# A change to a kernel

A Trainium2 kernel in Tile. Each change is traced through the code before it is run; then its result is given, and at the end why.

## The inputs

From the reference program:

~~~python
kernel_name = 'mk_conv_preact_d4_conv_nhwc128_9ff2d5'
~~~

The reference program's inputs, by name, type and shape:

~~~text
x: float32 [1, 256, 256, 128]
L0_conv_ln_gamma: float32 [128]
L0_conv_ln_beta: float32 [128]
L0_conv_Wq: float32 [128, 128]
L0_conv_Wk: float32 [128, 128]
L0_conv_Wv: float32 [128, 128]
L0_conv_Wb: float32 [128, 4]
L0_conv_Wg: float32 [128, 128]
L0_conv_Wout: float32 [128, 128]
L1_conv_w_in: float32 [512, 128]
L1_conv_conv_w: float32 [256, 1, 3, 3]
L1_conv_conv_b: float32 [256]
L1_conv_x_proj_w: float32 [4, 40, 256]
L1_conv_dt_w: float32 [4, 256, 8]
L1_conv_dt_b: float32 [4, 256]
L1_conv_A_logs: float32 [1024, 16]
L1_conv_Ds: float32 [1024]
L1_conv_ln_w: float32 [256]
L1_conv_ln_b: float32 [256]
L1_conv_w_out: float32 [128, 256]
L2_conv_fw0: float32 [128, 128, 32, 2]
L2_conv_fw1: float32 [128, 128, 32, 2]
L2_conv_w1: float32 [128, 512]
L2_conv_b1: float32 [512]
L2_conv_w2: float32 [512, 128]
L2_conv_b2: float32 [128]
L3_conv_Wf: float32 [128, 128]
L3_conv_bf: float32 [128]
L3_conv_Wi: float32 [128, 128]
L3_conv_bi: float32 [128]
L3_conv_Wd: float32 [128, 128]
L3_conv_bd: float32 [128]
L3_conv_A_real: float32 [64, 7, 7]
L3_conv_A_imag: float32 [64, 7, 7]
L3_conv_B_real: float32 [64, 7, 7]
L3_conv_B_imag: float32 [64, 7, 7]
~~~

## The kernel

This version passes the check below. Parts that the changes do not touch are left out, as marked.

~~~python
from contextlib import ExitStack
import numpy as np
import concourse.bacc as bacc
import concourse.bass as bass
import concourse.tile as tile
from concourse import mybir
from concourse.bass_utils import run_bass_kernel_spmd
F32 = mybir.dt.float32
AF = mybir.ActivationFunctionType
ALU = mybir.AluOpType
AX = mybir.AxisListType
PSUM = bass.MemoryType.PSUM
DRAM = bass.MemoryType.DRAM
P = 128
S = 256
NPOS = S * S
CH = 512
NCH = NPOS // CH
GN_EPS = 1e-5
LN_EPS = 1e-5
EXP_LN = "natural_log_exp_and_others"
class Ctx:
    def __init__(self, tc, t, pool):
        self.tc, self.nc, self.t = tc, tc.nc, t
        nc = self.nc
        self.ident = load(nc, pool, t["c_ident"], "ident")
        self.avg128 = load(nc, pool, t["c_avg128"], "avg128")
        self.gavg = load(nc, pool, t["c_gavg"], "gavg")
        self.ones = pool.tile([P, P], F32, name="ones")
        nc.vector.memset(self.ones, 1.0)
        self.eps = pool.tile([P, 1], F32, name="eps")
        nc.vector.memset(self.eps, 1e-5)
        self.stats = [pool.tile([P, NCH, 6], F32, name=f"stats{i}") for i in range(2)]
        self.pool = pool
def load(nc, pool, src, name):
    to = pool.tile(list(src.shape), F32, name=name)
    nc.sync.dma_start(to, src)
    return to
def group_norm_coef(c, stats, name):
    nc = c.nc
    ab = c.pool.tile([P, 2], F32, name=f"ab_{name}")
    with c.tc.tile_pool(name=f"gn_{name}", bufs=1) as sb, c.tc.tile_pool(
        name=f"gnp_{name}", bufs=1, space=PSUM
    ) as ps:
        mv = sb.tile([P, 2], F32, name="gn_mv")
        nc.vector.bn_aggr(mv, stats)
        mean = ps.tile([P, 1], F32, name="gn_mean")
        nc.tensor.matmul(mean, c.gavg, mv[:, 0:1], start=True, stop=True)
        off = sb.tile([P, 1], F32, name="gn_off")
        nc.vector.tensor_tensor(off, mv[:, 0:1], mean, ALU.subtract)
        part = sb.tile([P, 1], F32, name="gn_part")
        nc.vector.scalar_tensor_tensor(part, off, off, mv[:, 1:2], ALU.mult, ALU.add)
        var = ps.tile([P, 1], F32, name="gn_var")
        nc.tensor.matmul(var, c.gavg, part, start=True, stop=True)
        sd = sb.tile([P, 1], F32, name="gn_sd")
        nc.scalar.activation(sd, var, AF.Sqrt, bias=c.eps)
# ... lines 57 to 59 left out
def stream_stats(c, x, stats):
    with c.tc.tile_pool(name="xs", bufs=4) as sb:
        for b in range(NPOS // 2048):
            xt = sb.tile([P, 2048], F32, name="xs_t")
            c.nc.sync.dma_start(xt, x[:, bass.ts(b, 2048)])
            for j in range(4):
                c.nc.vector.bn_stats(stats[:, 4 * b + j, :], xt[:, bass.ts(j, CH)])
def layer0(c, x, x1, ab, stats):
    tc, nc, t = c.tc, c.nc, c.t
    BL = 2048
    NB = NPOS // BL
    NH = 4
    with ExitStack() as ctx:
        dram = ctx.enter_context(tc.tile_pool(name="l0_dram", bufs=1, space=DRAM))
        wp = ctx.enter_context(tc.tile_pool(name="l0_w", bufs=1))
        zs = dram.tile([P, NPOS], F32, name="l0_z")
        bs = dram.tile([NH, S, S], F32, name="l0_bias")
# ... lines 77 to 81 left out
        with ExitStack() as a:
            io = a.enter_context(tc.tile_pool(name="l0a_io", bufs=3))
            wk = a.enter_context(tc.tile_pool(name="l0a_wk", bufs=2))
            ps = a.enter_context(tc.tile_pool(name="l0a_ps", bufs=2, space=PSUM))
            for b in range(NB):
                sl = bass.ts(b, BL)
                xt = io.tile([P, BL], F32, name="l0a_x")
                nc.sync.dma_start(xt, x[:, sl])
                nc.vector.tensor_scalar(xt, xt, ab[:, 0:1], ab[:, 1:2], ALU.mult, ALU.add)
                d = wk.tile([P, BL], F32, name="l0a_d")
                var = ps.tile([P, CH], F32, name="l0a_var")
                for j in range(4):
                    cs = bass.ts(j, CH)
                    dp = ps.tile([P, CH], F32, name="l0a_dp")
                    nc.tensor.matmul(dp, cent, xt[:, cs], start=True, stop=True)
                    nc.vector.tensor_copy(d[:, cs], dp)
                    sq = wk.tile([P, CH], F32, name="l0a_sq")
# ... lines 99 to 102 left out
                rs = wk.tile([P, CH], F32, name="l0a_rs")
                nc.scalar.activation(rs, var, AF.Sqrt, bias=c.eps)
                nc.vector.reciprocal(rs, rs)
                bias = wk.tile([NH, BL], F32, name="l0a_bias")
                for j in range(4):
                    cs = bass.ts(j, CH)
                    r = slice(32 * j, 32 * j + 1)
                    bc = ps.tile([P, CH], F32, name="l0a_bc")
# ... lines 111 to 113 left out
                    bp = ps.tile([NH, CH], F32, name="l0a_bp")
# ... lines 115 to 118 left out
        with ExitStack() as a:
            one = a.enter_context(tc.tile_pool(name="l0b_one", bufs=1))
            io = a.enter_context(tc.tile_pool(name="l0b_io", bufs=2))
            wk = a.enter_context(tc.tile_pool(name="l0b_wk", bufs=2))
            ps_s = a.enter_context(tc.tile_pool(name="l0b_s", bufs=1, space=PSUM))
            ps_1 = a.enter_context(tc.tile_pool(name="l0b_1", bufs=1, space=PSUM))
            bias = one.tile([P, NH, 2, S], F32, name="l0b_bias")
# ... lines 126 to 129 left out
            for b in range(NB):
                sl = bass.ts(b, BL)
                z = io.tile([P, BL], F32, name="l0b_z")
                nc.sync.dma_start(z, zs[:, sl])
                xt = io.tile([P, BL], F32, name="l0b_x")
                nc.sync.dma_start(xt, x[:, sl])
                q = wk.tile([P, BL], F32, name="l0b_q")
                k = wk.tile([P, BL], F32, name="l0b_k")
                g = wk.tile([P, BL], F32, name="l0b_g")
                v = wk.tile([P, 16, P], F32, name="l0b_v")
                for j in range(4):
                    cs = bass.ts(j, CH)
                    mm = ps_1.tile([P, CH], F32, name="l0b_mm")
                    nc.tensor.matmul(mm, w["g"], z[:, cs], start=True, stop=True)
                    nc.scalar.activation(g[:, cs], mm, AF.Sigmoid)
                for j in range(4):
                    cs = bass.ts(j, CH)
                    mm = ps_1.tile([P, CH], F32, name="l0b_mm")
                    nc.tensor.matmul(mm, w["q"], z[:, cs], start=True, stop=True)
                    nc.scalar.activation(q[:, cs], mm, AF.Copy, scale=float(1.0 / np.sqrt(32)))
                    mm = ps_1.tile([P, CH], F32, name="l0b_mm")
                    nc.tensor.matmul(mm, w["k"], z[:, cs], start=True, stop=True)
                    nc.vector.tensor_copy(k[:, cs], mm)
                    mm = ps_1.tile([P, 4, P], F32, name="l0b_mm")
# ... lines 154 to 158 left out
                for r in range(8):
                    rows = bass.ts(r, S)
                    if r % 2 == 0:
                        gated = wk.tile([P, CH], F32, name="l0b_gated")
                    sc = ps_s.tile([P, NH, 2, S], F32, name="l0b_sc")
# ... lines 164 to 173 left out
                    e = wk.tile([P, 2 * NH, S], F32, name="l0b_e")
# ... lines 175 to 177 left out
                    top = wk.tile([P, 2 * NH], F32, name="l0b_top")
                    nc.vector.tensor_reduce(top, e, AX.X, ALU.max, negate=True)
                    den = wk.tile([P, 2 * NH], F32, name="l0b_den")
# ... lines 181 to 188 left out
                    op = ps_1.tile([P, S], F32, name="l0b_op")
                    at = []
                    for kt in range(2):
                        tp = ps_1.tile([P, NH, 2, P], F32, name="l0b_tp")
# ... lines 193 to 197 left out
                        ts_ = wk.tile([P, NH, S], F32, name=f"l0b_at{kt}")
# ... lines 199 to 210 left out
                    if r % 2 == 1:
                        j = r // 2
                        cs = bass.ts(j, CH)
                        mm = ps_1.tile([P, CH], F32, name="l0b_mm")
# ... lines 215 to 218 left out
def conv_block(c, x1, ab, xc, xct):
    tc, nc, t = c.tc, c.nc, c.t
    R = 32
    with ExitStack() as a:
        one = a.enter_context(tc.tile_pool(name="l1a_one", bufs=1))
        xp_ = a.enter_context(tc.tile_pool(name="l1a_x", bufs=1))
        wk = a.enter_context(tc.tile_pool(name="l1a_wk", bufs=2))
        ps = a.enter_context(tc.tile_pool(name="l1a_ps", bufs=4, space=PSUM))
        win = one.tile([P, 256], F32, name="l1a_win")
        nc.sync.dma_start(win, t["l1_win"][:, 0:256])
        taps = one.tile([P, 9, 256], F32, name="l1a_taps")
# ... lines 230 to 232 left out
        for b in range(S // R):
            h0 = b * R
            lo, hi = max(h0 - 1, 0), min(h0 + R + 1, S)
            xp = xp_.tile([P, R + 2, S + 2], F32, name="l1a_xp")
# ... lines 237 to 242 left out
            nc.sync.dma_start(inner, x1[:, lo * S : hi * S].rearrange("p (h w) -> p h w", w=S))
            nc.vector.tensor_scalar(inner, inner, ab[:, 0:1], ab[:, 1:2], ALU.mult, ALU.add)
            for dh in range(2):
                ds_ = slice(dh * P, dh * P + P)
                o = wk.tile([P, R, S], F32, name="l1a_o")
                for r in range(0, R, 2):
                    mm = ps.tile([P, 2, S], F32, name="l1a_mm")
                    for tap in range(9):
# ... lines 251 to 257 left out
                        )
                    nc.scalar.activation(o[:, r : r + 2], mm, AF.Silu, bias=cb[:, dh : dh + 1])
                nc.sync.dma_start(xc[ds_, h0 * S : (h0 + R) * S], o.rearrange("p h w -> p (h w)"))
                ot = wk.tile([P, S, R], F32, name="l1a_ot")
                nc.gpsimd.tensor_copy(ot, o.rearrange("p h w -> p w h"))
                nc.sync.dma_start(
                    xct[ds_].rearrange("p (w h) -> p w h", h=S)[:, :, h0 : h0 + R], ot
                )
def scan_pass(c, k, src, prev, dst, w):
    tc, nc = c.tc, c.nc
    rev = k >= 2
    BL = 1024
    NB = src.shape[1] // BL
    NJ = BL // CH
    G = 4
    with ExitStack() as a:
        st = a.enter_context(tc.tile_pool(name=f"l1b_st{k}", bufs=1))
        io = a.enter_context(tc.tile_pool(name=f"l1b_io{k}", bufs=2))
        bcp = a.enter_context(tc.tile_pool(name=f"l1b_bc{k}", bufs=3))
        wk = a.enter_context(tc.tile_pool(name=f"l1b_wk{k}", bufs=2))
        dram = a.enter_context(tc.tile_pool(name=f"l1b_dr{k}", bufs=3, space=DRAM))
        ps2 = a.enter_context(tc.tile_pool(name=f"l1b_p2{k}", bufs=2, space=PSUM))
        ps1 = a.enter_context(tc.tile_pool(name=f"l1b_p1{k}", bufs=1, space=PSUM))
        state = st.tile([P, 2, 16], F32, name="l1b_state")
        nc.vector.memset(state, 0.0)
        for b in range(NB - 1, -1, -1) if rev else range(NB):
            sl = bass.ts(b, BL)
            xc = io.tile([P, 2, BL], F32, name="l1b_xc")
            nc.sync.dma_start(xc, src[:, sl].rearrange("(h p) t -> p h t", p=P))
            yo = io.tile([P, 2, BL], F32, name="l1b_yo")
            if rev:
                nc.sync.dma_start(yo, prev[:, sl].rearrange("(h p) t -> p h t", p=P))
            xd = io.tile([40, BL], F32, name="l1b_xd")
            for j in range(NJ):
                cs = bass.ts(j, CH)
                mm = ps2.tile([P, CH], F32, name="l1b_mm")
                for dh in range(2):
                    nc.tensor.matmul(
                        mm[:40], w["xproj"][:, dh, k, :], xc[:, dh, cs], start=dh == 0, stop=dh == 1
                    )
                nc.scalar.copy(xd[:, cs], mm[:40])
            bc = dram.tile([32, BL], F32, name="l1b_bc")
            nc.sync.dma_start(bc, xd[8:40])
            for j in range(NJ - 1, -1, -1) if rev else range(NJ):
                cs = bass.ts(j, CH)
                delta, du, y = [], [], []
                for dh in range(2):
                    mm = ps2.tile([P, CH], F32, name="l1b_mm")
                    nc.tensor.matmul(
                        mm, w["dt"][:, k, dh * P : dh * P + P], xd[0:8, cs], start=True, stop=True
                    )
                    big = wk.tile([P, CH], F32, name="l1b_big")
                    tail = wk.tile([P, CH], F32, name="l1b_tail")
                    dtb = w["dtb"][:, k, dh : dh + 1]
                    nc.scalar.activation(tail, mm, AF.Abs, bias=dtb)
                    nc.scalar.activation(big, mm, AF.Relu, bias=dtb)
                    nc.scalar.activation(tail, tail, AF.Exp, scale=-1.0)
                    nc.scalar.activation(tail, tail, AF.Ln, bias=1.0)
                    dl = wk.tile([P, CH], F32, name=f"l1b_dl{dh}")
                    nc.gpsimd.tensor_tensor(dl, big, tail, ALU.add)
                    u = ps1.tile([P, CH], F32, name=f"l1b_du{dh}")
                    nc.vector.tensor_tensor(u, dl, xc[:, dh, cs], ALU.mult)
                    yp = ps1.tile([P, CH], F32, name=f"l1b_y{dh}")
                    if rev:
                        nc.tensor.matmul(yp, c.ident, yo[:, dh, cs], start=True, stop=False)
                    else:
                        nc.tensor.matmul(yp, w["dsum"][:, k, dh], xc[:, dh, cs], start=True, stop=False)
                    delta.append(dl)
                    du.append(u)
                    y.append(yp)
                for n0 in range(0, 16, G):
                    bb = bcp.tile([P, G, CH], F32, name="l1b_bb")
                    nc.sync.dma_start(bb, bc[n0 : n0 + G, cs][None].to_broadcast([P, G, CH]))
                    cc = bcp.tile([P, G, CH], F32, name="l1b_cc")
                    nc.sync.dma_start(cc, bc[16 + n0 : 16 + n0 + G, cs][None].to_broadcast([P, G, CH]))
                    for dh in range(2):
                        db = wk.tile([P, G, CH], F32, name="l1b_db", bufs=3)
                        nc.vector.tensor_tensor(
                            db, bb, du[dh][:, None, :].to_broadcast([P, G, CH]), ALU.mult
                        )
                        h = wk.tile([P, G, CH], F32, name="l1b_h", bufs=3)
                        for i in range(G):
                            n = n0 + i
                            da = ps2.tile([P, CH], F32, name="l1b_da")
                            nc.scalar.activation(da, delta[dh], AF.Exp, scale=w["A"][:, k, dh, n : n + 1])
                            h_, a_, d_ = h[:, i], da[:, :], db[:, i]
                            if rev:
                                h_, a_, d_ = h_[:, ::-1], a_[:, ::-1], d_[:, ::-1]
                            nc.vector.tensor_tensor_scan(
                                h_, a_, d_, state[:, dh, n : n + 1], ALU.mult, ALU.add
                            )
                        nc.scalar.copy(state[:, dh, n0 : n0 + G], h[:, :, 0 if rev else CH - 1])
                        hc = wk.tile([P, G, CH], F32, name="l1b_hc")
                        nc.gpsimd.tensor_tensor(hc, h, cc, ALU.mult)
                        for i in range(G):
                            nc.tensor.matmul(
                                y[dh], c.ident, hc[:, i], start=False, stop=n0 + i == 15
                            )
                for dh in range(2):
                    nc.scalar.copy(yo[:, dh, cs], y[dh])
            nc.sync.dma_start(dst[:, sl].rearrange("(h p) t -> p h t", p=P), yo)
def scan_weights(c, pool):
    nc, t = c.nc, c.t
    w = {
        "xproj": load(nc, pool, t["l1_xproj"], "l1_xproj"),
        "dt": load(nc, pool, t["l1_dtw"], "l1_dtw"),
        "dtb": load(nc, pool, t["l1_dtb"], "l1_dtb"),
        "A": load(nc, pool, t["l1_alog"], "l1_A"),
    }
    nc.scalar.activation(w["A"], w["A"], AF.Exp)
    nc.vector.tensor_scalar(w["A"], w["A"], -1.0, None, ALU.mult)
    ds_ = load(nc, pool, t["l1_ds"], "l1_ds")
    both = pool.tile([P, 2, 2], F32, name="l1_both")
    nc.vector.tensor_tensor(both, ds_[:, 0:2], ds_[:, 2:4], ALU.add)
    w["dsum"] = pool.tile([P, 2, 2, P], F32, name="l1_dsum")
    for k in range(2):
        for dh in range(2):
            nc.vector.tensor_scalar(w["dsum"][:, k, dh], c.ident, both[:, k, dh : dh + 1], None, ALU.mult)
    return w
def scan_end(c, x1, ab, y02, y13, x2p, stats):
    tc, nc, t = c.tc, c.nc, c.t
    R, BL = 32, 2048
    with ExitStack() as a:
        one = a.enter_context(tc.tile_pool(name="l1c_one", bufs=1))
        big = a.enter_context(tc.tile_pool(name="l1c_big", bufs=3))
        io = a.enter_context(tc.tile_pool(name="l1c_io", bufs=2))
        wk = a.enter_context(tc.tile_pool(name="l1c_wk", bufs=2))
        ps2 = a.enter_context(tc.tile_pool(name="l1c_p2", bufs=2, space=PSUM))
        ps1 = a.enter_context(tc.tile_pool(name="l1c_p1", bufs=1, space=PSUM))
        wz = one.tile([P, 256], F32, name="l1c_wz")
        nc.sync.dma_start(wz, t["l1_win"][:, 256:512])
        wo = load(nc, one, t["l1_wout"], "l1c_wo")
        lnw = load(nc, one, t["l1_lnw"], "l1c_lnw")
        lnb = load(nc, one, t["l1_lnb"], "l1c_lnb")
        avg = load(nc, one, t["c_avg256"], "l1c_avg")
        for hb in range(S // R):
            yt = []
            for dh in range(2):
                ytd = big.tile([P, S, R], F32, name="l1c_yt")
# ... lines 397 to 401 left out
            for rb in range(R // 8):
                b = hb * (R // 8) + rb
                sl = bass.ts(b, BL)
                y = io.tile([P, 2, BL], F32, name="l1c_y")
                nc.sync.dma_start(y, y02[:, sl].rearrange("(h p) t -> p h t", p=P))
                xt = io.tile([P, BL], F32, name="l1c_x")
                nc.sync.dma_start(xt, x1[:, sl])
                xn = wk.tile([P, BL], F32, name="l1c_xn", bufs=1)
                nc.vector.tensor_scalar(xn, xt, ab[:, 0:1], ab[:, 1:2], ALU.mult, ALU.add)
                sz = wk.tile([P, 2, BL], F32, name="l1c_sz", bufs=1)
                for dh in range(2):
# ... lines 413 to 416 left out
                    for j in range(4):
                        mm = ps2.tile([P, CH], F32, name="l1c_mm")
# ... lines 419 to 422 left out
                var = ps1.tile([P, CH], F32, name="l1c_var")
                for j in range(4):
                    cs = bass.ts(j, CH)
                    mean = ps1.tile([P, CH], F32, name="l1c_mean")
                    for dh in range(2):
                        nc.tensor.matmul(mean, avg, y[:, dh, cs], start=dh == 0, stop=dh == 1)
                    for dh in range(2):
                        nc.vector.tensor_tensor(y[:, dh, cs], y[:, dh, cs], mean, ALU.subtract)
                        sq = wk.tile([P, CH], F32, name="l1c_sq")
# ... lines 432 to 435 left out
                rs = wk.tile([P, CH], F32, name="l1c_rs")
                nc.scalar.activation(rs, var, AF.Sqrt, bias=c.eps)
                nc.vector.reciprocal(rs, rs)
                for j in range(4):
                    cs = bass.ts(j, CH)
                    r = slice(32 * j, 32 * j + 1)
                    bc = ps1.tile([P, CH], F32, name="l1c_bc")
                    nc.tensor.matmul(bc, c.ones[r], rs[r], start=True, stop=True)
                    out = ps1.tile([P, CH], F32, name="l1c_out")
                    for dh in range(2):
                        yc = y[:, dh, cs]
                        nc.vector.tensor_tensor(yc, yc, bc, ALU.mult)
                        nc.scalar.activation(
                            yc, yc, AF.Identity, scale=lnw[:, dh : dh + 1], bias=lnb[:, dh : dh + 1]
                        )
                        nc.gpsimd.tensor_tensor(yc, yc, sz[:, dh, cs], ALU.mult)
                        nc.tensor.matmul(out, wo[:, dh], yc, start=dh == 0, stop=dh == 1)
                    x2 = wk.tile([P, CH], F32, name="l1c_x2")
                    nc.vector.tensor_tensor(x2, out, xt[:, cs], ALU.add)
                    nc.vector.bn_stats(stats[:, 4 * b + j, :], x2)
                    tp = ps2.tile([P, 4, P], F32, name="l1c_tp")
                    for i in range(4):
                        nc.tensor.transpose(tp[:, i], x2[:, bass.ts(i, P)], c.ident)
                    xo = wk.tile([P, 4, P], F32, name="l1c_xo")
                    nc.scalar.copy(xo, tp)
                    nc.sync.dma_start(
                        x2p[bass.ds(b * BL + j * CH, CH)].rearrange("(i p) c -> p i c", p=P), xo
                    )
def layer1(c, x1, x2p, ab, stats):
    tc = c.tc
    with ExitStack() as ctx:
        dram = ctx.enter_context(tc.tile_pool(name="l1_dram", bufs=1, space=DRAM))
        xc = dram.tile([256, NPOS], F32, name="l1_xc")
        xct = dram.tile([256, NPOS], F32, name="l1_xct")
        y = [dram.tile([256, NPOS], F32, name=f"l1_y{k}") for k in range(4)]
        conv_block(c, x1, ab, xc, xct)
        with tc.tile_pool(name="l1_w", bufs=1) as wp:
            tc.keep_in_program_order(c.nc.scalar.preload_act_table_set(EXP_LN))
            w = scan_weights(c, wp)
            for k in (0, 2, 1, 3):
                scan_pass(c, k, (xc, xct)[k % 2], y[k % 2], y[k], w)
        scan_end(c, x1, ab, y[2], y[3], x2p, stats)
def spectral_axis(c, axis, x2p, ab, fwd, wt, ys):
    tc, nc = c.tc, c.nc
    n = f"l2{'yx'[axis]}"
    with ExitStack() as a:
        one = a.enter_context(tc.tile_pool(name=f"{n}_one", bufs=1))
        io = a.enter_context(tc.tile_pool(name=f"{n}_io", bufs=3))
        wk = a.enter_context(tc.tile_pool(name=f"{n}_wk", bufs=2))
        ps = a.enter_context(tc.tile_pool(name=f"{n}_ps", bufs=3, space=PSUM))
        xf = one.tile([P, 64, S], F32, name="l2_xf")
        for b in range(S // 8):
            xt = io.tile([P, 2, 8, P], F32, name="l2_xt")
            if axis == 0:
                for nt in range(2):
                    nc.sync.dma_start(
                        xt[:, nt], x2p.rearrange("(m n p) c -> n p m c", n=2, p=P)[nt, :, bass.ts(b, 8)]
                    )
            else:
                nc.sync.dma_start(
                    xt, x2p.rearrange("(m p n) c -> p m n c", p=P, n=S)[:, :, bass.ts(b, 8)]
                )
            mm = ps.tile([P, 8, 64], F32, name="l2_mm")
            for i in range(8):
                for nt in range(2):
                    nc.tensor.matmul(mm[:, i], xt[:, nt, i], fwd[:, nt], start=nt == 0, stop=nt == 1)
            nc.vector.tensor_scalar(
                xf[:, :, bass.ts(b, 8)], mm.rearrange("p i f -> p f i"), ab[:, 0:1], None, ALU.mult
            )
        dc = one.tile([P, 1], F32, name="l2_dc")
        nc.vector.tensor_scalar(dc, ab[:, 1:2], float(np.sqrt(S)), None, ALU.mult)
        nc.vector.tensor_scalar(xf[:, 0], xf[:, 0], dc, None, ALU.add)
        for g in range(4):
            w4 = wk.tile([P, 8, 4, P], F32, name="l2_w4")
            src = wt[:, bass.ts(g, 8)]
            nc.sync.dma_start(w4[:, :, 0:2], src)
            nc.vector.tensor_scalar(w4[:, :, 2], w4[:, :, 1], -1.0, None, ALU.mult)
            nc.gpsimd.tensor_copy(w4[:, :, 3], w4[:, :, 0])
            yo = [wk.tile([P, 8, 2, P], F32, name=f"l2_yo{mt}") for mt in range(2)]
            for i in range(8):
                f = 2 * (8 * g + i)
                for mt in range(2):
                    mm = ps.tile([P, 2, P], F32, name="l2_mx")
                    for part in range(2):
                        nc.tensor.matmul(
                            mm,
                            xf[:, f + part, bass.ts(mt, P)],
                            w4[:, i, 2 * part : 2 * part + 2],
                            start=part == 0,
                            stop=part == 1,
                        )
                    nc.scalar.copy(yo[mt][:, i], mm)
            for mt in range(2):
                nc.sync.dma_start(
                    ys[bass.ts(mt, P), bass.ts(g, 16)], yo[mt].rearrange("p f r o -> p (f r) o")
                )
def layer2(c, x2p, x3, ab, stats):
    tc, nc, t = c.tc, c.nc, c.t
    with ExitStack() as ctx:
        dram = ctx.enter_context(tc.tile_pool(name="l2_dram", bufs=1, space=DRAM))
        one = ctx.enter_context(tc.tile_pool(name="l2_one", bufs=1))
        ys = [dram.tile([S, 64, P], F32, name=f"l2_ys{i}") for i in range(2)]
        xx = dram.tile([S, S, P], F32, name="l2_xx")
# ... lines 539 to 545 left out
        with ExitStack() as a:
            io = a.enter_context(tc.tile_pool(name="l2i_io", bufs=3))
            ps = a.enter_context(tc.tile_pool(name="l2i_ps", bufs=4, space=PSUM))
            for b in range(S // 16):
                yt = io.tile([64, 16, P], F32, name="l2i_y")
                nc.sync.dma_start(yt, ys[1][bass.ts(b, 16)].rearrange("n f o -> f n o"))
                for mt in range(2):
                    o = io.tile([P, 16, P], F32, name="l2i_o")
                    for g in range(4):
                        mm = ps.tile([P, 4, P], F32, name="l2i_mm")
# ... lines 556 to 564 left out
        with ExitStack() as a:
            io = a.enter_context(tc.tile_pool(name="l2f_io", bufs=2))
            wk = a.enter_context(tc.tile_pool(name="l2f_wk", bufs=2))
            ps = a.enter_context(tc.tile_pool(name="l2f_ps", bufs=2, space=PSUM))
            for b in range(S // 8):
                yt = io.tile([64, 8, P], F32, name="l2f_y")
                nc.sync.dma_start(yt, ys[0][bass.ts(b, 8)].rearrange("m f o -> f m o"))
                xv = io.tile([P, 16, P], F32, name="l2f_xx")
# ... lines 573 to 575 left out
                xt = io.tile([P, 16, P], F32, name="l2f_x")
                nc.sync.dma_start(xt, x2p.rearrange("(i p) c -> p i c", p=P)[:, bass.ts(b, 16)])
                xo = io.tile([P, 2048], F32, name="l2f_xo")
                for j in range(4):
                    hp = ps.tile([P, CH], F32, name="l2f_hp")
# ... lines 581 to 592 left out
                    hs = wk.tile([P, CH], F32, name="l2f_hs")
                    nc.vector.tensor_copy(hs, hp)
                    act = wk.tile([P, 4, CH], F32, name="l2f_act")
                    for q in range(4):
                        fp = ps.tile([P, CH], F32, name="l2f_fp")
# ... lines 598 to 602 left out
                    op = ps.tile([P, CH], F32, name="l2f_op")
# ... lines 604 to 613 left out
def kernel_spectra(c, dram_t):
    tc, nc, t = c.tc, c.nc, c.t
    with ExitStack() as a:
        one = a.enter_context(tc.tile_pool(name="l3k_one", bufs=1))
        wk = a.enter_context(tc.tile_pool(name="l3k_wk", bufs=2))
        ps = a.enter_context(tc.tile_pool(name="l3k_ps", bufs=2, space=PSUM))
# ... lines 620 to 622 left out
        for ut in range(2):
            us = bass.ts(ut, P)
            o = wk.tile([P, 2, 7, 2, 2, 64], F32, name="l3k_o")
            for q0, nq in ((0, 4), (4, 3)):
                qs = slice(q0, q0 + nq)
                re = ps.tile([P, nq, 2, 64], F32, name="l3k_re")
                nc.tensor.matmul(re, phase[:, 0, us], kr[:, qs], start=True, stop=False)
                nc.tensor.matmul(re, phase[:, 1, us], ki[:, qs], start=False, stop=True)
                im = ps.tile([P, nq, 2, 64], F32, name="l3k_im")
# ... lines 632 to 641 left out
def layer3(c, x3, out, ab):
    tc, nc, t = c.tc, c.nc, c.t
    NT = 8
    BL = NT * P
    with ExitStack() as a:
        dram = a.enter_context(tc.tile_pool(name="l3_dram", bufs=1, space=DRAM))
        one = a.enter_context(tc.tile_pool(name="l3_one", bufs=1))
        spec = dram.tile([S, 14, 256], F32, name="l3_spec")
        kernel_spectra(c, spec)
        io = a.enter_context(tc.tile_pool(name="l3_io", bufs=2))
        wk = a.enter_context(tc.tile_pool(name="l3_wk", bufs=2))
        tmp = a.enter_context(tc.tile_pool(name="l3_tmp", bufs=1))
        ps_g = a.enter_context(tc.tile_pool(name="l3_pg", bufs=3, space=PSUM))
        ps_s = a.enter_context(tc.tile_pool(name="l3_ps", bufs=2, space=PSUM))
        ps_r = a.enter_context(tc.tile_pool(name="l3_pr", bufs=1, space=PSUM))
        wall = one.tile([P, 4, P], F32, name="l3_wall")
        ball = one.tile([1, 3, P], F32, name="l3_ball")
# ... lines 659 to 664 left out
        tiny = one.tile([P, 1], F32, name="l3_tiny")
        nc.vector.memset(tiny, 1e-8)
        def swapped(m):
            return m[:, :, ::-1]
        for b in range(NPOS // BL):
            sl = bass.ts(b, BL)
            xt = io.tile([P, BL], F32, name="l3_x")
            nc.sync.dma_start(xt, x3[:, sl])
            tu = io.tile([14, 4, 256], F32, name="l3_tu")
            nc.sync.dma_start(tu, spec[bass.ts(b, 4)].rearrange("u r f -> r u f"))
            xn = wk.tile([P, BL], F32, name="l3_xn")
            nc.vector.tensor_scalar(xn, xt, ab[:, 0:1], ab[:, 1:2], ALU.mult, ALU.add)
            sp = wk.tile([P, NT, 4, 64], F32, name="l3_sp")
            fi = wk.tile([P, NT, 4, 64], F32, name="l3_fi")
            dx = wk.tile([P, NT, 4, 64], F32, name="l3_dx")
            for i in range(NT):
                if i % 2 == 0:
                    sps = ps_s.tile([P, 2, 256], F32, name="l3_sps")
# ... lines 683 to 689 left out
            amp = wk.tile([P, NT, 2, 64], F32, name="l3_amp")
            nc.scalar.activation(amp, sp[:, :, 0:2], AF.Square)
            mag = tmp.tile([P, NT, 64], F32, name="l3_mag")
            nc.gpsimd.tensor_tensor(mag, amp[:, :, 0], amp[:, :, 1], ALU.add)
            nc.scalar.activation(mag, mag, AF.Sqrt, bias=tiny)
            sg = tmp.tile([P, NT, 64], F32, name="l3_sg")
            nc.scalar.activation(sg, mag, AF.Sigmoid)
            for i in range(NT):
                gp = ps_g.tile([P, 8, 64], F32, name="l3_gp")
# ... lines 699 to 706 left out
            aa = wk.tile(full, F32, name="l3_aa")
            nc.gpsimd.tensor_tensor(aa, sp[:, :, 0:2], sg[:, :, None].to_broadcast(full), ALU.mult)
            tc.keep_in_program_order(nc.scalar.preload_act_table_set(EXP_LN))
            tail = wk.tile(full, F32, name="l3_tail")
# ... lines 711 to 713 left out
            gi = wk.tile(full, F32, name="l3_gi")
# ... lines 715 to 717 left out
            v = wk.tile(full, F32, name="l3_v")
            u = wk.tile(full, F32, name="l3_u")
# ... lines 720 to 724 left out
            p = wk.tile(full, F32, name="l3_p")
            q = wk.tile(full, F32, name="l3_q")
# ... lines 727 to 731 left out
            for step in range(4):
                m1 = wk.tile(full, F32, name="l3_m1")
                m2 = wk.tile(full, F32, name="l3_m2")
# ... lines 735 to 738 left out
                if step < 3:
                    tr = tmp.tile(half, F32, name="l3_tr")
                    qq = tmp.tile(half, F32, name="l3_qq")
                    nc.gpsimd.tensor_tensor(tr, p[:, :, 0], p[:, :, 1], ALU.add)
                    nc.gpsimd.tensor_tensor(qq, q[:, :, 0], q[:, :, 1], ALU.mult)
                    p2 = wk.tile(full, F32, name="l3_p")
                    q2 = wk.tile(full, F32, name="l3_q")
# ... lines 746 to 749 left out
            o = io.tile([P, NT, P], F32, name="l3_o")
            for g in range(NT // 4):
                rp = ps_r.tile([P, 4, P], F32, name="l3_rp")
# ... lines 753 to 761 left out
def program(tc, t, out):
    with ExitStack() as ctx:
        pool = ctx.enter_context(tc.tile_pool(name="shared", bufs=1))
        dram = ctx.enter_context(tc.tile_pool(name="dram", bufs=1, space=DRAM))
        c = Ctx(tc, t, pool)
        x1 = dram.tile([P, NPOS], F32, name="x1")
        x2p = dram.tile([NPOS, P], F32, name="x2p")
        x3 = dram.tile([P, NPOS], F32, name="x3")
# ... lines 770 to 773 left out
        layer3(c, x3, out, group_norm_coef(c, c.stats[1], "3"))
def constants():
    eye = np.eye(P)
    k = np.arange(32)
# ... lines 778 to 784 left out
    got = {
# ... lines 786 to 792 left out
        "c_phase_h": np.stack([np.cos(ph), np.sin(ph), -np.sin(ph)], 1),
        "c_phase_w": np.concatenate([np.cos(ph), np.sin(ph)], 0),
    }
    return {n: np.ascontiguousarray(v, dtype=np.float32) for n, v in got.items()}
def laid_out(i):
    l0 = {n: i[f"L0_conv_{n}"] for n in ("ln_gamma", "ln_beta", "Wq", "Wk", "Wv", "Wb", "Wg", "Wout")}
    l1 = {
        n: i[f"L1_conv_{n}"]
        for n in (
            "w_in", "conv_w", "conv_b", "x_proj_w", "dt_w", "dt_b", "A_logs", "Ds", "ln_w", "ln_b", "w_out"
        )
    }
# ... lines 805 to 809 left out
    got = {
        "x": i["x"].reshape(NPOS, P).T,
        "l0_gamma": l0["ln_gamma"].reshape(P, 1),
        "l0_beta": l0["ln_beta"].reshape(P, 1),
        "l0_wq": l0["Wq"],
        "l0_wk": l0["Wk"],
# ... lines 816 to 818 left out
        "l0_wb": l0["Wb"],
        "l1_win": l1["w_in"].T,
        "l1_conv": l1["conv_w"].reshape(256, 9).T,
        "l1_convb": l1["conv_b"].reshape(2, P).T,
        "l1_xproj": l1["x_proj_w"].transpose(2, 0, 1).reshape(2, P, 4, 40).transpose(1, 0, 2, 3),
        "l1_dtw": l1["dt_w"].transpose(2, 0, 1),
        "l1_dtb": l1["dt_b"].reshape(4, 2, P).transpose(2, 0, 1),
        "l1_alog": l1["A_logs"].reshape(4, 2, P, 16).transpose(2, 0, 1, 3),
        "l1_ds": l1["Ds"].reshape(4, 2, P).transpose(2, 0, 1),
        "l1_lnw": l1["ln_w"].reshape(2, P).T,
        "l1_lnb": l1["ln_b"].reshape(2, P).T,
        "l1_wout": l1["w_out"].T.reshape(2, P, P).transpose(1, 0, 2),
        "l2_fw0": l2["fw0"].transpose(0, 2, 3, 1),
        "l2_fw1": l2["fw1"].transpose(0, 2, 3, 1),
        "l2_w1": l2["w1"],
        "l2_b1": l2["b1"].reshape(4, P).T,
        "l2_w2": l2["w2"].reshape(4, P, P).transpose(1, 0, 2),
        "l2_b2": l2["b2"].reshape(P, 1),
        "l3_kr": np.stack([l3["A_real"], l3["B_real"]]).transpose(2, 3, 0, 1),
        "l3_ki": np.stack([l3["A_imag"], l3["B_imag"]]).transpose(2, 3, 0, 1),
    }
    for n in "fid":
        got[f"l3_w{n}"] = l3[f"W{n}"]
        got[f"l3_b{n}"] = l3[f"b{n}"].reshape(1, P)
    return {n: np.ascontiguousarray(v) for n, v in got.items()}
def kernel(**inputs):
    arrays = {**laid_out({n: np.asarray(v) for n, v in inputs.items()}), **constants()}
    nc = bacc.Bacc("TRN2", target_bir_lowering=False, num_devices=1)
    t = {
        n: nc.dram_tensor(f"in_{n}", a.shape, mybir.dt.from_np(a.dtype), kind="ExternalInput").ap()
        for n, a in arrays.items()
    }
    out = nc.dram_tensor("out", (NPOS, P), F32, kind="ExternalOutput").ap()
    with tile.TileContext(nc) as tc:
        program(tc, t, out)
    r = run_bass_kernel_spmd(nc, [{f"in_{n}": a for n, a in arrays.items()}], core_ids=[0])
    return r.results[0]["out"].reshape(1, S, S, P)
~~~

## The check

Each version is built for the chip and then run in the instruction-level simulator with its race detector on. The run must end, and the outputs must be finite and agree with the reference within bounds. A version can fail by a data race, a semaphore race, a deadlock, NaN or inf, wrong values, a read of memory that it has not written, or a refusal by the build. The simulator fills memory that was never written with NaN and refuses most reads of bytes that still belong to an earlier tile. Tile gives a tile its slot at its first write; tiles of one tag take their slots in the order in which the code first writes them, while other ready work may be reordered; a deadlock over slots is found when the kernel is built.

## Change 1, to the kernel above

~~~diff
--- before.py
+++ after.py
@@ -263,105 +263,238 @@
                 nc.sync.dma_start(
                     xct[ds_].rearrange("p (w h) -> p w h", h=S)[:, :, h0 : h0 + R], ot
                 )
-def scan_pass(c, k, src, prev, dst, w):
+def scan_stream(c, xc2, y, w):
     tc, nc = c.tc, c.nc
-    rev = k >= 2
-    BL = 1024
-    NB = src.shape[1] // BL
-    NJ = BL // CH
-    G = 4
+    G, BL, NG = 4, 1024, 8
+    on_pool = (2, 4, 6)
+    chunks = []
+    for k in range(4):
+        order = range(NCH - 1, -1, -1) if k >= 2 else range(NCH)
+        chunks += [(k, i) for i in order]
+    N = len(chunks)
     with ExitStack() as a:
-        st = a.enter_context(tc.tile_pool(name=f"l1b_st{k}", bufs=1))
-        io = a.enter_context(tc.tile_pool(name=f"l1b_io{k}", bufs=2))
-        bcp = a.enter_context(tc.tile_pool(name=f"l1b_bc{k}", bufs=3))
-        wk = a.enter_context(tc.tile_pool(name=f"l1b_wk{k}", bufs=2))
-        dram = a.enter_context(tc.tile_pool(name=f"l1b_dr{k}", bufs=3, space=DRAM))
-        ps2 = a.enter_context(tc.tile_pool(name=f"l1b_p2{k}", bufs=2, space=PSUM))
-        ps1 = a.enter_context(tc.tile_pool(name=f"l1b_p1{k}", bufs=1, space=PSUM))
-        state = st.tile([P, 2, 16], F32, name="l1b_state")
-        nc.vector.memset(state, 0.0)
-        for b in range(NB - 1, -1, -1) if rev else range(NB):
-            sl = bass.ts(b, BL)
+        st = a.enter_context(tc.tile_pool(name="l1b_st", bufs=1))
+        io = a.enter_context(tc.tile_pool(name="l1b_io", bufs=2))
+        bcp = a.enter_context(tc.tile_pool(name="l1b_bc", bufs=3))
+        wk = a.enter_context(tc.tile_pool(name="l1b_wk", bufs=2))
+        dram = a.enter_context(tc.tile_pool(name="l1b_dr", bufs=4, space=DRAM))
+        ps2 = a.enter_context(tc.tile_pool(name="l1b_p2", bufs=2, space=PSUM))
+        ps1 = a.enter_context(tc.tile_pool(name="l1b_p1", bufs=1, space=PSUM))
+        states = [st.tile([P, 2, 16], F32, name=f"l1b_state{k}") for k in range(4)]
+        xds = [st.tile([64, CH], F32, name=f"l1b_xd{i}") for i in range(3)]
+        for s in states:
+            nc.vector.memset(s, 0.0)
+        for xd in xds:
+            nc.vector.memset(xd[32:64], 1.0)
+        ys = [ps1.tile([P, CH], F32, name=f"l1b_y{dh}") for dh in range(2)]
+        dus = [ps1.tile([P, CH], F32, name=f"l1b_du{dh}") for dh in range(2)]
+        blocks, bcs, bbs, ccs, mms, tails, dls, dbs, hs, hcs = ({} for _ in range(10))
+        def cols(ch):
+            return bass.ds(chunks[ch][1] * CH % BL, CH)
+        def load_block(ch):
+            if ch >= N:
+                return
+            k, i = chunks[ch]
+            sl = bass.ts(i * CH // BL, BL)
             xc = io.tile([P, 2, BL], F32, name="l1b_xc")
-            nc.sync.dma_start(xc, src[:, sl].rearrange("(h p) t -> p h t", p=P))
+            nc.sync.dma_start(xc, xc2[k % 2][:, sl].rearrange("(h p) t -> p h t", p=P))
             yo = io.tile([P, 2, BL], F32, name="l1b_yo")
-            if rev:
-                nc.sync.dma_start(yo, prev[:, sl].rearrange("(h p) t -> p h t", p=P))
-            xd = io.tile([40, BL], F32, name="l1b_xd")
-            for j in range(NJ):
-                cs = bass.ts(j, CH)
-                mm = ps2.tile([P, CH], F32, name="l1b_mm")
-                for dh in range(2):
-                    nc.tensor.matmul(
-                        mm[:40], w["xproj"][:, dh, k, :], xc[:, dh, cs], start=dh == 0, stop=dh == 1
-                    )
-                nc.scalar.copy(xd[:, cs], mm[:40])
-            bc = dram.tile([32, BL], F32, name="l1b_bc")
+            if k >= 2:
+                nc.sync.dma_start(yo, y[k - 2][:, sl].rearrange("(h p) t -> p h t", p=P))
+            blocks[ch] = blocks[ch + 1] = (xc, yo)
+        def xproj(ch):
+            if ch >= N:
+                return
+            k = chunks[ch][0]
+            mm = mms[ch, "x"] = ps2.tile([P, CH], F32, name="l1b_mm")
+            for dh in range(2):
+                nc.tensor.matmul(
+                    mm[:40],
+                    w["xproj"][:, dh, k, :],
+                    blocks[ch][0][:, dh, cols(ch)],
+                    start=dh == 0,
+                    stop=dh == 1,
+                )
+        def xd_copy(ch):
+            if ch >= N:
+                return
+            xd = xds[ch % 3]
+            nc.scalar.copy(xd[:40], mms.pop((ch, "x"))[:40])
+            bc = bcs[ch] = dram.tile([32, CH], F32, name="l1b_bc")
             nc.sync.dma_start(bc, xd[8:40])
-            for j in range(NJ - 1, -1, -1) if rev else range(NJ):
-                cs = bass.ts(j, CH)
-                delta, du, y = [], [], []
-                for dh in range(2):
-                    mm = ps2.tile([P, CH], F32, name="l1b_mm")
-                    nc.tensor.matmul(
-                        mm, w["dt"][:, k, dh * P : dh * P + P], xd[0:8, cs], start=True, stop=True
-                    )
-                    big = wk.tile([P, CH], F32, name="l1b_big")
-                    tail = wk.tile([P, CH], F32, name="l1b_tail")
-                    dtb = w["dtb"][:, k, dh : dh + 1]
-                    nc.scalar.activation(tail, mm, AF.Abs, bias=dtb)
-                    nc.scalar.activation(big, mm, AF.Relu, bias=dtb)
-                    nc.scalar.activation(tail, tail, AF.Exp, scale=-1.0)
-                    nc.scalar.activation(tail, tail, AF.Ln, bias=1.0)
-                    dl = wk.tile([P, CH], F32, name=f"l1b_dl{dh}")
-                    nc.gpsimd.tensor_tensor(dl, big, tail, ALU.add)
-                    u = ps1.tile([P, CH], F32, name=f"l1b_du{dh}")
-                    nc.vector.tensor_tensor(u, dl, xc[:, dh, cs], ALU.mult)
-                    yp = ps1.tile([P, CH], F32, name=f"l1b_y{dh}")
-                    if rev:
-                        nc.tensor.matmul(yp, c.ident, yo[:, dh, cs], start=True, stop=False)
-                    else:
-                        nc.tensor.matmul(yp, w["dsum"][:, k, dh], xc[:, dh, cs], start=True, stop=False)
-                    delta.append(dl)
-                    du.append(u)
-                    y.append(yp)
-                for n0 in range(0, 16, G):
-                    bb = bcp.tile([P, G, CH], F32, name="l1b_bb")
-                    nc.sync.dma_start(bb, bc[n0 : n0 + G, cs][None].to_broadcast([P, G, CH]))
-                    cc = bcp.tile([P, G, CH], F32, name="l1b_cc")
-                    nc.sync.dma_start(cc, bc[16 + n0 : 16 + n0 + G, cs][None].to_broadcast([P, G, CH]))
-                    for dh in range(2):
-                        db = wk.tile([P, G, CH], F32, name="l1b_db", bufs=3)
-                        nc.vector.tensor_tensor(
-                            db, bb, du[dh][:, None, :].to_broadcast([P, G, CH]), ALU.mult
-                        )
-                        h = wk.tile([P, G, CH], F32, name="l1b_h", bufs=3)
-                        for i in range(G):
-                            n = n0 + i
-                            da = ps2.tile([P, CH], F32, name="l1b_da")
-                            nc.scalar.activation(da, delta[dh], AF.Exp, scale=w["A"][:, k, dh, n : n + 1])
-                            h_, a_, d_ = h[:, i], da[:, :], db[:, i]
-                            if rev:
-                                h_, a_, d_ = h_[:, ::-1], a_[:, ::-1], d_[:, ::-1]
-                            nc.vector.tensor_tensor_scan(
-                                h_, a_, d_, state[:, dh, n : n + 1], ALU.mult, ALU.add
-                            )
-                        nc.scalar.copy(state[:, dh, n0 : n0 + G], h[:, :, 0 if rev else CH - 1])
-                        hc = wk.tile([P, G, CH], F32, name="l1b_hc")
-                        nc.gpsimd.tensor_tensor(hc, h, cc, ALU.mult)
-                        for i in range(G):
-                            nc.tensor.matmul(
-                                y[dh], c.ident, hc[:, i], start=False, stop=n0 + i == 15
-                            )
-                for dh in range(2):
-                    nc.scalar.copy(yo[:, dh, cs], y[dh])
-            nc.sync.dma_start(dst[:, sl].rearrange("(h p) t -> p h t", p=P), yo)
+        def load_b(m):
+            if m < 4 * N:
+                n0 = m % 4 * G
+                bb = bbs[m] = bcp.tile([P, G, CH], F32, name="l1b_bb")
+                nc.sync.dma_start(bb, bcs[m // 4][n0 : n0 + G][None].to_broadcast([P, G, CH]))
+        def load_c(m):
+            if m < 4 * N:
+                n0 = 16 + m % 4 * G
+                cc = ccs[m] = bcp.tile([P, G, CH], F32, name="l1b_cc")
+                nc.sync.dma_start(cc, bcs[m // 4][n0 : n0 + G][None].to_broadcast([P, G, CH]))
+        def dt(ch, dh):
+            if ch >= N:
+                return
+            mm = mms[ch, dh] = ps2.tile([P, CH], F32, name="l1b_mm")
+            nc.tensor.matmul(
+                mm,
+                w["dt"][:, chunks[ch][0], dh * P : dh * P + P],
+                xds[ch % 3][0:41],
+                start=True,
+                stop=True,
+            )
+        def softplus(ch, dh, part):
+            if ch >= N:
+                return
+            if part == 0:
+                tails[ch, dh] = wk.tile([P, CH], F32, name="l1b_tail")
+                nc.scalar.activation(tails[ch, dh], mms[ch, dh], AF.Abs)
+            elif part == 1:
+                nc.scalar.activation(tails[ch, dh], tails[ch, dh], AF.Exp, scale=-1.0)
+            else:
+                nc.scalar.activation(tails[ch, dh], tails[ch, dh], AF.Ln, bias=1.0)
+        def delta(ch, dh):
+            if ch >= N:
+                return
+            dl = dls[ch, dh] = wk.tile([P, CH], F32, name=f"l1b_dl{dh}")
+            nc.vector.scalar_tensor_tensor(
+                dl, mms.pop((ch, dh)), 0.0, tails.pop((ch, dh)), ALU.max, ALU.add
+            )
+            nc.vector.tensor_tensor(dus[dh], dl, blocks[ch][0][:, dh, cols(ch)], ALU.mult)
+        def du_copy(ch):
+            if ch >= N:
+                return
+            dls[ch, "du"] = wk.tile([P, CH], F32, name="l1b_dus")
+            nc.scalar.copy(dls[ch, "du"], dus[0])
+        def b_product(g):
+            ch, j = divmod(g, NG)
+            if ch >= N:
+                return
+            dh = j % 2
+            db = dbs[g] = wk.tile([P, G, CH], F32, name="l1b_db", bufs=4)
+            if j in on_pool:
+                eng, du = nc.gpsimd, dls[ch, "du"]
+            else:
+                eng, du = nc.vector, dus[dh]
+            eng.tensor_tensor(db, bbs[g // 2], du[:, None, :].to_broadcast([P, G, CH]), ALU.mult)
+        def scans(g, extras):
+            ch, j = divmod(g, NG)
+            k, dh, n0, rev = chunks[ch][0], j % 2, j // 2 * G, chunks[ch][0] >= 2
+            db = dbs.pop(g)
+            h = hs[g] = wk.tile([P, G, CH], F32, name="l1b_h", bufs=3)
+            for i in range(G):
+                n = n0 + i
+                da = ps2.tile([P, CH], F32, name="l1b_da")
+                nc.scalar.activation(da, dls[ch, dh], AF.Exp, scale=w["A"][:, k, dh, n : n + 1])
+                h_, a_, d_ = h[:, i], da[:, :], db[:, i]
+                if rev:
+                    h_, a_, d_ = h_[:, ::-1], a_[:, ::-1], d_[:, ::-1]
+                nc.vector.tensor_tensor_scan(
+                    h_, a_, d_, states[k][:, dh, n : n + 1], ALU.mult, ALU.add
+                )
+                if i % 2 == 1:
+                    if i == 1 and g:
+                        keep_state(g - 1)
+                    for extra in extras[i // 2]:
+                        extra()
+        def keep_state(g):
+            ch, j = divmod(g, NG)
+            k, dh, n0 = chunks[ch][0], j % 2, j // 2 * G
+            nc.scalar.copy(states[k][:, dh, n0 : n0 + G], hs[g][:, :, 0 if k >= 2 else CH - 1])
+        def c_product(g):
+            hc = hcs[g] = wk.tile([P, G, CH], F32, name="l1b_hc")
+            nc.gpsimd.tensor_tensor(hc, hs[g], ccs[g // 2], ALU.mult)
+            hs.pop(g - 1, None)
+        def y_start(ch, dh):
+            k = chunks[ch][0]
+            xc, yo = blocks[ch]
+            if k >= 2:
+                nc.tensor.matmul(ys[dh], c.ident, yo[:, dh, cols(ch)], start=True, stop=False)
+            else:
+                nc.tensor.matmul(
+                    ys[dh], w["dsum"][:, k, dh], xc[:, dh, cols(ch)], start=True, stop=False
+                )
+        def sums(g):
+            ch, j = divmod(g, NG)
+            if j < 2:
+                y_start(ch, j)
+            hc = hcs.pop(g)
+            for i in range(G):
+                nc.tensor.matmul(
+                    ys[j % 2], c.ident, hc[:, i], start=False, stop=j // 2 * G + i == 15
+                )
+        def y_out(ch, dh):
+            if ch < 0:
+                return
+            k, i = chunks[ch]
+            yo = blocks[ch][1]
+            nc.scalar.copy(yo[:, dh, cols(ch)], ys[dh])
+            if dh == 1 and ch % 2 == 1:
+                sl = bass.ts(i * CH // BL, BL)
+                nc.sync.dma_start(y[k][:, sl].rearrange("(h p) t -> p h t", p=P), yo)
+        a.enter_context(tc.manual_schedule())
+        load_block(0)
+        for ch in range(2):
+            xproj(ch)
+            xd_copy(ch)
+        for m in range(3):
+            load_b(m)
+            load_c(m)
+        for dh in range(2):
+            dt(0, dh)
+            for part in range(3):
+                softplus(0, dh, part)
+            delta(0, dh)
+        du_copy(0)
+        for g in range(3):
+            b_product(g)
+        for ch in range(N):
+            for s in range(NG):
+                g = NG * ch + s
+                nxt = ch + 1
+                if s == 0:
+                    dt(nxt, 0)
+                    dt(nxt, 1)
+                    if ch % 2 == 0:
+                        load_block(ch + 2)
+                b_product(g + 3)
+                extras = [[], []]
+                if s == 1:
+                    extras = [[lambda: y_out(ch - 1, 0)], [lambda: softplus(nxt, 0, 0)]]
+                if s == 2:
+                    extras = [[lambda: y_out(ch - 1, 1)], [lambda: softplus(nxt, 0, 1)]]
+                if s == 3:
+                    extras = [[lambda: softplus(nxt, 0, 2)], [lambda: softplus(nxt, 1, 0)]]
+                if s == 4:
+                    extras = [[lambda: softplus(nxt, 1, 1)], [lambda: softplus(nxt, 1, 2)]]
+                if s == 5:
+                    extras = [[lambda: du_copy(nxt)], []]
+                if s == 6:
+                    extras = [[lambda: xd_copy(ch + 2)], []]
+                scans(g, extras)
+                if s == 3:
+                    delta(nxt, 0)
+                if s == 4:
+                    delta(nxt, 1)
+                if s == 5:
+                    xproj(ch + 2)
+                if g >= 2:
+                    sums(g - 2)
+                c_product(g)
+                if s % 2 == 1:
+                    load_b(g // 2 + 3)
+                if s % 2 == 1:
+                    load_c(g // 2 + 3)
+        keep = N * NG
+        sums(keep - 2)
+        y_out(N - 1, 0)
+        sums(keep - 1)
+        y_out(N - 1, 1)
 def scan_weights(c, pool):
     nc, t = c.nc, c.t
     w = {
         "xproj": load(nc, pool, t["l1_xproj"], "l1_xproj"),
         "dt": load(nc, pool, t["l1_dtw"], "l1_dtw"),
-        "dtb": load(nc, pool, t["l1_dtb"], "l1_dtb"),
         "A": load(nc, pool, t["l1_alog"], "l1_A"),
     }
     nc.scalar.activation(w["A"], w["A"], AF.Exp)
@@ -472,8 +605,7 @@
         with tc.tile_pool(name="l1_w", bufs=1) as wp:
             tc.keep_in_program_order(c.nc.scalar.preload_act_table_set(EXP_LN))
             w = scan_weights(c, wp)
-            for k in (0, 2, 1, 3):
-                scan_pass(c, k, (xc, xct)[k % 2], y[k % 2], y[k], w)
+            scan_stream(c, (xc, xct), y, w)
         scan_end(c, x1, ab, y[2], y[3], x2p, stats)
 def spectral_axis(c, axis, x2p, ab, fwd, wt, ys):
     tc, nc = c.tc, c.nc
@@ -821,8 +953,9 @@
         "l1_conv": l1["conv_w"].reshape(256, 9).T,
         "l1_convb": l1["conv_b"].reshape(2, P).T,
         "l1_xproj": l1["x_proj_w"].transpose(2, 0, 1).reshape(2, P, 4, 40).transpose(1, 0, 2, 3),
-        "l1_dtw": l1["dt_w"].transpose(2, 0, 1),
-        "l1_dtb": l1["dt_b"].reshape(4, 2, P).transpose(2, 0, 1),
+        "l1_dtw": np.concatenate(
+            [l1["dt_w"].transpose(2, 0, 1), np.zeros((32, 4, 256), np.float32), l1["dt_b"][None]]
+        ),
         "l1_alog": l1["A_logs"].reshape(4, 2, P, 16).transpose(2, 0, 1, 3),
         "l1_ds": l1["Ds"].reshape(4, 2, P).transpose(2, 0, 1),
         "l1_lnw": l1["ln_w"].reshape(2, P).T,
~~~

### Trace

1. The hunks, in order.
- `scan_pass` becomes `scan_stream`: one stream of 4 × 128 = 512 chunks of 512 columns, in the order k = 0, 1, 2, 3, with k ≥ 2 walked backwards.
- Pools: `l1b_io` 2 (tags `l1b_xc`, `l1b_yo`), `l1b_bc` 3, `l1b_wk` 2 (`l1b_db` 4, `l1b_h` 3), DRAM 4. PSUM has `l1b_mm` 2, `l1b_da` 2, and single `l1b_y0/1` and `l1b_du0/1`.
- The three `xds` tiles are [64, 512]; rows 32:64 are preset to 1.
- The whole stream body runs under `a.enter_context(tc.manual_schedule())`.
- `scan_weights` drops `dtb`; `layer1` calls the stream; `l1_dtw` becomes 8 + 32 + 1 = 41 rows.

2. Bias folding. `xd[:40]` is rewritten per chunk and row 40 keeps the 1.0 from `memset(xd[32:64], 1.0)`. The matmul takes `xds[ch % 3][0:41]` with a 41-row weight: rows 8 to 39 are zeros and row 40 is `dt_b`. The products with zero are finite, because rows 0:40 are written by `scalar.copy`. `xd_copy(ch + 2)` overwrites the tile of ch − 1, whose `dt` and DMA were issued earlier. The values and the lifetime are sound.

3. Softplus. `ALU.max` with 0.0, then add `tail`, gives relu(x) + ln(1 + exp(−|x|)). It reads one PSUM tensor (`mm`) and one SBUF tensor. The Trainium skill's page on PSUM allows a VectorE instruction at most one PSUM tensor input, so this operand set is legal. Pool products use `dls[ch, "du"]`, an SBUF copy, so GpSimd never touches PSUM.

4. PSUM. Four tags in `ps1` and two tags times two in `ps2` make 8 banks, exactly the limit.
- `l1b_mm`: `dt(nxt, 0)` and `dt(nxt, 1)` are written at s = 0 and read by `delta` after s = 3 and s = 4. `xproj(ch + 2)` takes a slot at s = 5 and is copied out inside s = 6. At the next s = 0 both slots are free.
- `dus[0]` is rewritten at s = 3. The current chunk's later even groups 2, 4, 6 read the copy. `dus[1]` is rewritten after s = 4; group 7 is multiplied at the start of s = 4. Neither is overwritten early.
- `ys[0]`: group 6 of ch − 1 is summed at s = 0, `y_out(ch - 1, 0)` runs in s = 1, and `y_start(ch, 0)` comes after the scans of s = 2. `ys[1]` is the same, one step later. The order holds.

5. Rings in `wk` and `bcp`.
- `l1b_db`: at g, groups g to g + 3 are live, four slots.
- `l1b_h`: `keep_state(g - 1)` runs inside `scans(g)`, so at most g − 1 and g are live in three slots.
- `l1b_hc`: `sums(g - 2)` precedes `c_product(g)`, two slots.
- `l1b_bb` and `l1b_cc`: at odd g, `load_b(g // 2 + 3)` follows the last reader of slot g // 2. At g = 3, index 4 is loaded from `bcs[1]`, which the prologue wrote; at g = 5, `b_product(8)` reads it. These close.

6. Chunk geometry. For k = 2 the first chunk has i = 127: block 127·512 // 1024 = 63, column 512; then i = 126 gives block 63, column 0. Pairs always share a block. `y[0]` is complete long before ch = 254, where k = 2's first load is issued.

7. SBUF: `io` 32 KiB, `bcp` 48, `db` 32, `h` 24, `hc` 16, the 2 KiB tiles 16, `xds` 6, plus shared tiles and weights of roughly 16. That is near 190 KiB, well under about 208.

8. `l1b_xc` with two slots. `load_block(ch + 2)` at even ch, s = 0 needs the slot of block (ch − 2, ch − 1). Its last reader is `y_start(ch - 1, 1)`, issued at chunk ch − 1, s = 3. That is earlier, so the ring closes.

9. `l1b_yo` with two slots, k < 2. The first write is `y_out(ch, 0)`, issued at chunk ch + 1, s = 1. For block (0, 1) the life runs from chunk 1, s = 1 to the store in `y_out(1, 1)` at chunk 2, s = 2. The next block begins at chunk 3, s = 1. Never more than one is live there.

10. `l1b_yo`, k ≥ 2. Now `load_block` itself writes it: `nc.sync.dma_start(yo, y[k - 2]...)`. Does a third live tile arise?
- ch = 254, s = 0: `load_block(256)` writes yo(256). Live: yo(252), until `y_out(253, 1)` at 254, s = 2. yo(250) ended at 252, s = 2, so yo(256) takes its slot.
- ch = 255, s = 1: `y_out(254, 0)` first writes yo(254), into the slot that yo(252) released at 254, s = 2.
- ch = 256, s = 0: `load_block(258)` writes yo(258). yo(254) still awaits `y_out(255, 0)` at s = 1 and `y_out(255, 1)` with its store at s = 2. yo(256) is in use until chunk 258. Both slots are held.

11. Can anything let that load through? It needs the release of yo(254), which needs the store `nc.sync.dma_start(y[k][:, sl]..., yo)` of chunk 255. That store is issued after the load, on the same `nc.sync` queue, and under `manual_schedule` the code's order is the schedule. The load waits for the store and the store sits behind the load: a cycle. Only a scheduler free to move the store ahead of the blocked load would escape, and the name of the context denies that freedom. The steady state of k = 2 has the same shape: at ch = 258, yo(256) is live to s = 2, yo(258) is live, and yo(260) is wanted at s = 0.

12. Remaining places. `state` tiles are separate per k and zeroed; the reversed scan keeps column 0, as `0 if k >= 2 else CH - 1` states. The lambdas run within the same iteration, so their captured `ch` and `nxt` are right. The last chunk's helpers return on `ch >= N`. Lines of `layer1` shown suffice for the call.

13. Forecast: the arithmetic and the other rings hold, and the fault is the `l1b_yo` ring, with three live tiles in two slots from chunk 256. It follows from program order alone, and the build should report the slot deadlock before any value is computed. The remaining doubt is how strictly `manual_schedule` holds the order.

Verdict before the run: it deadlocks (chance of passing: 14 in 100).

### Result

The version deadlocked.

~~~text
DeadlockException: Deadlock detected!
Tile l1b_yo_79993 (needed by I-79994, InstDMACopy from kernel.py::303) is waiting for a slot of tag 'l1b_yo' (without tag= or offset=, a tile's tag is its name) of pool 'l1b_io' (bufs=2); all of that tag's slots are held by l1b_yo_79096, l1b_yo_79544.
Tile l1b_da_80116 (needed by I-80117, InstActivation from kernel.py::388) is waiting for a slot of tag 'l1b_da' (without tag= or offset=, a tile's tag is its name) of pool 'l1b_p2' (bufs=2); all of that tag's slots are held by l1b_da_80108, l1b_da_80111.
If the tiles on a line above must be live at the same time, raise bufs= for their tag or give some of them another tag.
  line 985, in kernel: with tile.TileContext(nc) as tc:
~~~

## Trying a fix

Steps 10 and 11 found it: l1b_yo_79993, needed by the `prev`-style load I-79994, is yo(258); l1b_yo_79096 and l1b_yo_79544 are yo(254) and yo(256). The waiting l1b_da_80116 follows from the blocked `nc.sync` queue. A third slot keeps the prefetch.

~~~diff
--- before.py
+++ after.py
@@ -299,5 +299,5 @@
             xc = io.tile([P, 2, BL], F32, name="l1b_xc")
             nc.sync.dma_start(xc, xc2[k % 2][:, sl].rearrange("(h p) t -> p h t", p=P))
-            yo = io.tile([P, 2, BL], F32, name="l1b_yo")
+            yo = io.tile([P, 2, BL], F32, name="l1b_yo", bufs=3)
             if k >= 2:
                 nc.sync.dma_start(yo, y[k - 2][:, sl].rearrange("(h p) t -> p h t", p=P))
~~~

At even ch in k ≥ 2 the live tiles are yo(ch − 2), yo(ch) and yo(ch + 2); yo(ch − 4) was stored at chunk ch − 2, s = 2, so three slots suffice. The cost is 8 KiB per partition, taking roughly 190 KiB to 198 KiB, under about 208. The other rings close in program order. What remains is a wrong value or race in the reversed passes. Chance of passing: 88 in 100.

The patched version passed the check.

The run bears out the third slot: both waits in the message are gone, and the check's reference comparison and race detector found no fault behind them; the patched version was not run on a chip. The patch cures the fault. It keeps the early load and every line of the order, and gives up 8 KiB per partition. The code shows another place: `load_block(ch + 2)` could be called later, after the s = 2 store.

## Why change 1 failed

Rule: under a fixed order, a load that needs a slot must not precede, on its queue, the store that frees that slot. It comes from the code and the message.

Before the change, `scan_pass` coded a block's store, which ends the life of its `yo`, ahead of the next block's loads, and did so without `manual_schedule`. A load therefore never stood in front of the store that it needed.

On a chip. The build stops while the instructions are being ordered, so no program exists and nothing reaches a chip.

The trace in hindsight. The forecast was right, and the cause is the reported one, found in steps 10 and 11; the tile ids fit the chunk that step 10 names, and the patched version passed with a third slot alone.

Step 12 is false in a detail: "helpers return on `ch >= N`". `load_b` and `load_c` are guarded by `if m < 4 * N`. Nothing rests on it. Step 8 names the last reader of `l1b_xc` rightly only for k < 2: for k ≥ 2 `y_start` reads `yo`, and the last reader is `delta(ch - 1, 1)`, at chunk ch − 2 after s = 4. That is earlier still, so the ring closes all the same.

Step 11 read the fixed order from the name `manual_schedule`, a guess; the deadlock agrees with it. Neither step 11 nor step 13 foresaw the `l1b_da` line. No second fault was named, and none showed.

To carry over. When a change prefetches into a ring tile under a fixed schedule, count the live tiles at the load's own place in the code, separately for passes where the load, rather than a later copy, is the first write. Then check that the ring has a slot to spare there, or that neither the store freeing the oldest slot nor anything that this store waits for stands behind that load on its queue.
